# A change to a kernel

A Trainium2 kernel in raw Bass. Each change is traced through the code before it is run; then its result is given, and at the end why.

## The inputs

The reference program's inputs, by name, type and shape:

~~~text
L0_attn_dense: float32 [32, 256, 128]
L0_attn_adj_rows: int32 [16384]
L0_attn_adj_cols: int32 [16384]
L0_attn_adj_vals: float32 [16384]
L0_attn_wq: float32 [128, 32]
L0_attn_wk: float32 [128, 32]
L0_attn_wv_w: float32 [128, 128]
L0_attn_wv_b: float32 [128]
L0_attn_qkv_w: float32 [128, 1536]
L0_attn_out_w: float32 [512, 128]
L0_attn_out_b: float32 [128]
L0_attn_conv_w: float32 [8, 1, 33, 1]
L0_ffn_rhs: float32 [128, 128]
L1_attn_wq: float32 [128, 128]
L1_attn_bq: float32 [128]
L1_attn_wu: float32 [128, 128]
L1_attn_bu: float32 [128]
L1_ffn_router_w: float32 [128, 8]
L1_ffn_w0_kernel: float32 [8, 128, 688]
L1_ffn_w1_kernel: float32 [8, 128, 688]
L1_ffn_wo_kernel: float32 [8, 688, 128]
~~~

## The kernel

This version passes the check below. Parts that the changes do not touch are left out, as marked.

~~~python
from contextlib import ExitStack
import concourse.bass as bass
from concourse import mybir
F32 = mybir.dt.float32
BF16 = mybir.dt.bfloat16
I32 = mybir.dt.int32
ALU = mybir.AluOpType
ACT = mybir.ActivationFunctionType
AX = mybir.AxisListType
RMAX = bass.bass_isa.ReduceOp.max
RADD = bass.bass_isa.ReduceOp.add
P = 128
D = 128
NB, SEQ = 32, 256
TG = 8
NG = NB * SEQ // (TG * P)
# ... lines 17 to 30 left out
E, CAP = 8, 256
HID = 688
HBLK = -(-HID // P)
HMAIN = (HBLK - 1) * P
HLAST = HID - HMAIN
HALF = P // 2
AH, AD = 16, 8
AB = SEQ // AH
CT = 256
CB = CT // AB
NC = TG * P // CT
ARENA = 22272
KR = 6 * AD
PB = 8
NPC = TG * P // (PB * AB)
QT = 4 * AB
NQ = 2 * NPC
QUAD = AH * QT
DEPTH = 4
MROWS = 96
A_SCALE = float(D) ** -0.5
class Sems(dict):
    def __init__(self, make):
        super().__init__()
        self.make = make
# ... lines 56 to 58 left out
class Chain:
    def __init__(self, eng, sem, base):
        self.eng, self.sem, self.base, self.k = eng, sem, base, 0
    def step(self, ins):
        ins.then_inc(self.sem, 1)
        self.k += 1
    def wait(self):
        self.eng.wait_ge(self.sem, self.base + self.k)
    def link(self, ins):
        self.step(ins)
        self.wait()
def build(nc, ins, out):
    ctx = ExitStack()
    with ctx:
        def sb(name, shape, dt=F32):
            return ctx.enter_context(nc.sbuf_tensor(name, shape, dt))
        S = Sems(lambda name: ctx.enter_context(nc.semaphore(name)))
# ... lines 76 to 81 left out
        H = PS[:, 2:6, :]
        Y = PS[:, 6:8, :]
        X = sb("X", [P, NG * TG, D])
        W0 = sb("W0", [P, E, HMAIN])
        W1 = sb("W1", [P, E, HMAIN])
        WT = sb("WT", [P, E, HALF + HLAST])
# ... lines 88 to 115 left out
        def carve_small(shape):
            n = 1
            for v in shape:
                n *= v
            a = small[:, pos_small[0]:pos_small[0] + n]
            pos_small[0] += n
            if len(shape) == 2:
                a = a.rearrange("p (a b) -> p a b", a=shape[0])
            return a
        st = carve_small((TG, 6))
        lsum, ldif, lvs, lq, lvar, lstd, lrstd, lnmr = [carve_small((TG,)) for _ in range(8)]
        amax, qscale, qinv = [carve_small((TG,)) for _ in range(3)]
# ... lines 128 to 133 stand in the diff
        scf = carve_small((2, TG))
        off = carve_small((2 * (TG + 1), E)).rearrange("p (k t) e -> p k t e", k=2)
        cnt1 = carve_small((E,))
        gidx = [sb("gidx%d" % p, [P, 2, TG], I32) for p in range(2)]
        sidx = [sb("sidx%d" % p, [P, 2, TG], I32) for p in range(2)]
        AR = sb("AR", [P, ARENA])
        class Arena:
            def __init__(self, start):
                self.at = start
            def take(self, shape, dt=F32):
# ... lines 144 to 147 left out
                a = AR[:, self.at:self.at + words]
                self.at += words
                assert self.at <= ARENA, self.at
# ... lines 151 to 161 left out
        QP = ar.take((NPC, 3, 2 * QT), BF16)
        EX = Arena(ar.at).take((8, 512))
        hid = [ar.take((HBLK, CAP)) for _ in range(2)]
        gl = [ar.take((512,)) for _ in range(2)]
# ... lines 166 to 170 left out
        r1 = xn[:, :, :].rearrange("p a b -> p (a b)")
        xe = [ar.take((2, D)) for _ in range(2)]
        xeT = [ar.take((CAP,)) for _ in range(2)]
        ysb = ar.take((2, D))
        yT = ar.take((CAP,))
        yg = ar.take((2, TG, D))
# ... lines 177 to 207 left out
        ar.at = b_keep
# ... lines 209 to 233 left out
        QD = dram("QD", (NPC, 3, P, 2 * QT), BF16)
        KD = dram("KD", (NQ, 3, P, QT), BF16)
# ... lines 236 to 324 left out
        def q_dve(dve, n, g, l, rows, where):
# ... lines 326 to 338 left out
            def turned():
                dve.wait_ge(S["q_tr"], n + 1)
                dve.tensor_scalar(qT, side.bitcast(BF16), -QMAX, None, ALU.max).then_inc(S["q_qT"], 1)
            def scaled(h):
# ... lines 343 to 350 left out
                else:
                    xg = X[:, bass.ds(g * TG, TG), :]
                    dve.tensor_tensor(xg, xg, tmp[:, :, :], ALU.add).then_inc(S["x_done"], 1)
                    assert ch.k == Q_CH
            return quant, turned, lambda: scaled(0), lambda: scaled(1)
        def q_pool(pool, n, where):
            tmp, _, _, qI = where
            hold(pool, S["q_t"], TG * (n + 1))
            pool.tensor_scalar(qI, tmp[:, :, :], MAGIC, QMAX, ALU.subtract, ALU.min).then_inc(S["q_int"], 1)
        def q_pe(pe, n, where):
            _, side, qT, qI = where
            def turn():
                pe.wait_ge(S["q_int"], n + 1)
                yb = side.bitcast(BF16)
                for t in range(TG):
                    mm = pe.transpose(yb[:, t * P:(t + 1) * P], qI[:, t, :], identb[:, :])
                mm.then_inc(S["q_tr"], 1)
# ... lines 368 to 394 left out
        def e_dve(dve, n, g):
# ... lines 396 to 410 left out
            def add():
# ... lines 412 to 417 left out
                dve.tensor_tensor(xg, xg, tmp2, ALU.add).then_inc(S["x_done"], 1)
# ... lines 419 to 534 left out
        def table(p, g):
            if isinstance(g, int) and (p, g) in ((0, 0), (1, NG - 1)):
                return 1 - p
            return p
# ... lines 539 to 542 left out
        def scatter_pool(pool, p, g, before):
            tab = table(p, g)
            hold(pool, S["m_idx%d" % tab], filled(p, g))
            if before is not None:
                for b in range(2):
                    hold(pool, S["m_ld%d" % b], 16 * E // 2 * (before + 1))
            for k in range(2):
                for t in range(TG):
                    pool.indirect_dma_start(
                        XE[p], bass.IndirectOffsetOnAxis(ap=sidx[tab][:, k, t:t + 1], axis=0), xn[:, t, :], None,
                        bounds_check=E * CAP - 1, oob_is_err=False).then_inc(S["m_scatter%d" % p], 16)
        def gather_pool(pool, p, g, n, v):
            hold(pool, S["m_st"], LEAD + 16 * E * (n + 1))
            if not (isinstance(v, int) and v == 0):
                hold(pool, S["m_cmb"], v)
            for t in range(TG):
                for k in range(2):
                    pool.indirect_dma_start(
# ... lines 561 to 574 stand in the diff
                if lo == TG - 2:
                    i.then_inc(S["m_cmb"], 1)
                    dve.wait_ge(S["m_cmb"], v + 1)
                    dve.nop().then_inc(S["x_done"], 1)
            return [lambda lo=lo: part(lo) for lo in range(0, TG, 2)]
        NHP = HBLK // 2
        HP = E * NHP
        def whole(hp):
            return slice(0, 2 * CAP if hp + 1 < NHP else CAP)
        TAIL = slice(CAP, 2 * CAP)
        T0, T1 = slice(0, HLAST), slice(HALF, HALF + HLAST)
        def experts_dve(dve, n, beside):
            for e in range(E):
                for hp in range(NHP):
                    i = e * NHP + hp
                    beside(i)
                    if n is None:
                        continue
                    dve.wait_ge(S["m_gl"], HP * n + i + 1)
                    hf = hid[e % 2].rearrange("p a b -> p (a b)")[:, 2 * hp * CAP:2 * (hp + 1) * CAP]
                    cols = whole(hp)
                    ins = dve.tensor_tensor(hf[:, cols], gl[i % 2][:, cols], H[:, 2 * (i % 2) + 1, cols], ALU.mult)
# ... lines 597 to 660 stand in the diff
                for b in range(HBLK):
# ... lines 662 to 728 stand in the diff
            return min(NS, i + PB + 6, PB + 2 * (i + 1))
        SEP = scored(4)
        def slot_of(j):
            return next(i for i in range(NS) if scored(i) > j)
        def by_piece(v):
            return v.rearrange("p (c t) -> p c t", t=2 * QT)
        KP = [tmp[:, 0:TG // 2, :], tmp[:, TG // 2:, :], osb]
        KP = [v.rearrange("p a b -> p (a b)")[:, 0:TG * P // 2].bitcast(BF16) for v in KP]
        def queries(c, b):
            return QA[c % DEPTH].rearrange("p (g b t) -> p b g t", g=AH, b=PB)[:, b]
        def keys(c, rows, half, b):
            return KA[c % DEPTH][0:rows, b // 4, :].rearrange("p (h x j) -> p h j x", h=2, j=4)[:, half, b % 4, :]
        def afront_dve(dve, n, ch):
            dve.wait_ge(S["a_hi"], 2 * n + 2)
            ch.link(dve.tensor_tensor(by_piece(r1), by_piece(qTf), QP[:, :, 0, :], ALU.subtract))
            ch.link(dve.tensor_copy(QP[:, :, 1, :], by_piece(r1)))
            dve.tensor_tensor(QP[:, :, 2, :], by_piece(r1), QP[:, :, 1, :], ALU.subtract).then_inc(S["a_qp"], 1)
# ... lines 746 to 753 left out
        def afront_pe(pe, n, u):
            def half(h):
# ... lines 756 to 759 left out
                for k in range(2):
                    at = h * 512 + k * CT
                    mm = pe.matmul(SIDE[:, k * CT:(k + 1) * CT], wqT[:, :],
                                   xnT[:, at:at + CT].rearrange("p (j r t) -> p r j t", j=4, r=4),
# ... lines 764 to 766 left out
        def load_kq(sp, n, c):
            kr = KD[2 * c:2 * c + 2].rearrange("q a (d g) t -> (a d) q (g t)", g=AH)
            qr = QD[c].rearrange("a (d g) t -> (a d) (g t)", g=AH)
            for lo, hi, a in ((0, 24, 0), (24, 40, 0), (40, 48, 0)):
                sp.dma_start(KA[c % DEPTH][lo:hi, :, :], kr[a:a + hi - lo, :, :]
                             ).then_inc(S["a_kq%d" % (c % DEPTH)], 16)
# ... lines 773 to 788 stand in the diff
                hold(pool, S["a_od"], 64 * NC * n)
            for a in range(3):
                for r in range(2):
                    o = KP[a].rearrange("p (c r x j) -> p r c x j", r=2, x=AB, j=4)[:, r]
                    i = QP[:, :, a, r * QT:(r + 1) * QT].rearrange("p c (j t) -> p c t j", j=4)
                    k = pool.tensor_copy(o, i)
                    if r == 1:
                        k.then_inc(S["a_kp"], 1)
# ... lines 797 to 802 left out
        def attend_dve(dve, n, ch, beside):
            R = 2 * PB
            def values(c):
                dve.wait_ge(S["a_vt"], NPC * n + c + 1)
                if c >= 2:
                    dve.wait_ge(S["a_slot"], NS * n + PB * (c - 1) + 3)
                dve.tensor_copy(VA[c % 2].rearrange("p b h w -> p (b h) w")[:, :, 0:AD],
                                side_bank(c).rearrange("p (b d) -> p b d", d=AD)).then_inc(S["a_va"], 1)
            def maxima(c, b):
                if PB * c + b < SEP:
                    dve.wait_ge(S["a_s1"], SEP * n + PB * c + b + 1)
                else:
                    dve.wait_ge(S["a_slot"], NS * n + slot_of(PB * c + b) + 1)
# ... lines 816 to 832 left out
            done = PB
            for i in range(NS):
# ... lines 835 to 840 left out
                done = scored(i)
# ... lines 842 to 846 left out
        def attend_act(act, n, beside):
            def out(c, r):
                if 4 * c + r + 1 < NQ:
                    act.wait_ge(S["a_slot"], NS * n + 4 * (4 * c + r) + 7)
                else:
                    act.wait_ge(S["a_pv"], n + 1)
                if r == 0 and c >= 1:
                    act.wait_ge(S["a_od"], 64 * (NC * n + c))
                act.copy(osb[:, :, r * AB:(r + 1) * AB],
                         Y[:, r % 2, 0:256].rearrange("p (g t) -> p g t", g=AH)).then_inc(S["a_osb"], 1)
            for i in range(NS):
# ... lines 858 to 861 left out
                act.wait_ge(S["a_slot"], NS * n + i + 1)
# ... lines 863 to 867 left out
        def attend_pe(pe, n, beside, stored=None):
# ... lines 869 to 876 left out
            def scores(c, b):
                if b == 0:
                    pe.wait_ge(S["a_kq%d" % (c % DEPTH)], 16 * 9 * (NPC // DEPTH * n + c // DEPTH + 1))
# ... lines 880 to 894 left out
            def shifted(i):
                c, b = divmod(i, PB)
                o = H[:, 2 + i % 2, :]
                if i >= 2:
                    pe.wait_ge(S["a_ex"], NS * n + i - 1)
# ... lines 900 to 926 left out
            done = PB
            for i in range(NS):
# ... lines 929 to 934 left out
                done = scored(i)
                shifted(i)
                if c + 1 < NPC:
                    if li == 2:
                        if c == 0:
                            pe.wait_ge(S["m_ysb"], stored)
# ... lines 941 to 949 left out
        def attend_sp(sp, n, beside):
            for c in range(NC):
# ... lines 952 to 958 left out
                sp.wait_ge(S["a_osb"], 4 * (NC * n + c + 1))
# ... lines 960 to 963 left out
        def atail_sp(sp, n):
            sp.wait_ge(S["a_od"], 64 * NC * (n + 1))
# ... lines 966 to 968 left out
        def atail_dve(dve, n, g, ch):
# ... lines 970 to 979 left out
            def add(h):
# ... lines 981 to 984 left out
                if h == 1:
                    dve.wait_ge(S["a_add"], 2 * n + 2)
                    dve.nop().then_inc(S["x_done"], 1)
# ... lines 988 to 1012 left out
        def B(name, k=1):
            for sem, steps in B_STEPS.items():
# ... lines 1015 to 1288 left out
        def b_dve(dve):
# ... lines 1290 to 1328 left out
            dve.tensor_reduce(gmx[:, 1:2], cmx, AX.X, ALU.max).then_inc(B("gm")[0], 1)
# ... lines 1330 to 1371 left out
            with dve.Fori(0, PINV) as it:
                for a, (diag, ready, done) in enumerate(((7.0, "pv_p", "pv_u1"), (15.0, "pv_w", "pv_u2"),
                                                         (13.0, "pv_y", "pv_u3"))):
                    dve.wait_ge(S[ready], it + 1)
                    dve.scalar_tensor_tensor(U, ident2, diag, H[:, (0, 2, 3)[a], 0:2 * P].rearrange(
                        "p (a b) -> p a b", a=2), ALU.mult, ALU.subtract).then_inc(S[done], 1)
# ... lines 1378 to 1410 left out
        EXPERTS = (("m0", 0), ("m1", -2))
        SUMS = (("c1", -3), ("c0", 0))
        UPDATES = (("c1", -3), ("c0", 0), ("a", -1), ("e", 2), ("q", 2))
        FIRST, LOOP, LAST = -2, 3, NG + 2
        class Round:
            def __init__(self, i, r=None):
                self.i, self.r = i, r
            def has(self, d):
                return self.r is not None or 0 <= self.i + d < NG
            def g(self, d):
                return self.i + d if self.r is None else self.r + (self.i + d)
            def run(self, seq, kind, back=0):
                n = 0
                for j in range(FIRST, self.i - back + 1):
                    for name, d in seq:
                        if j == self.i - back and name == kind:
                            return n if self.r is None else self.r * len(seq) + n
# ... lines 1428 to 1436 stand in the diff
            def put(self, *pairs):
# ... lines 1438 to 1449 stand in the diff
            with eng.Fori(0, NG - 2 - LOOP) as r:
                one(Round(LOOP, r))
            for i in range(NG - 2, LAST + 1):
                one(Round(i))
        def r1_beside(R):
            if R.has(-2):
                return "m0" if R.r is not None or R.i < NG else "attention" if R.i == NG else "round before"
        NEXT = Round(NG + 1)
        def late(slot):
            return 9 + slot * 2 // 3
        def round_dve(dve):
            def r1(R):
                g = R.g(-2)
                ln = ln_dve(dve, L_MAIN + R.run(NORMS, "r1"), g)
# ... lines 1464 to 1496 stand in the diff
                    ta = atail_dve(dve, n, n, ch)
                    b.put((2, ta[6]), (4, ta[0]), (4, ta[1]), (5, ta[2]), (5, ta[3]), (7, ta[4]), (9, ta[5]))
                if R.has(2):
                    ge = R.g(2)
                    le = ln_dve(dve, L_MAIN + R.run(NORMS, "e"), ge)
# ... lines 1502 to 1504 left out
                    b.put((0, le[0]), (1, le[1]), (2, le[2]), (9, ee[0]), (10, ee[1]), (12, ee[2]), (13, ee[3]),
                          (13, lambda: hold(dve, S["x_done"], NG + R.run(UPDATES, "e") + 1)),
                          (13, lq_[0]), (14, lq_[1]), (15, lq_[2]), (18, qq[0]), (20, qq[1]), (21, qq[2]), (22, qq[3]))
                if R.has(0):
                    g = R.g(0)
                    la = ln_dve(dve, L_MAIN + R.run(NORMS, "a"), g)
                    b.put((3, lambda: hold(dve, S["x_done"], NG + R.run(UPDATES, "c0") + 1)),
                          (3, la[0]), (4, la[1]), (6, la[2]),
                          (19, lambda: afront_dve(dve, g, Chain(dve, S["a_ch"], g * A_CH))))
                if R.i == NG:
# ... lines 1515 to 1521 stand in the diff
                g = R.g(-2)
                ln = ln_act(act, L_MAIN + R.run(NORMS, "r1"), g)
# ... lines 1524 to 1536 stand in the diff
                    t0 = turn_act(act, R.run(TURNS, "r0"))
                    b.put((10, lr[0]))
                    if R.has(-2):
                        b.put((16, lambda: hold(act, S["m_scatter1"], 256 * (R.g(-2) + 1))))
                    elif R.i == 0:
# ... lines 1542 to 1554 stand in the diff
                    ta = turn_act(act, R.run(TURNS, "a"))
                    fa = afront_act(act, g)
                    b.put((5, la[0]))
                    if R.has(1):
                        b.put((7, lambda: hold(act, S["m_scatter0"], 256 * (R.g(1) + 1))))
                    b.put(*zip((7, 7, 8, 8), la[1:]), (12, ta[0]), (14, ta[1]), (15, fa[0]), (18, fa[1]))
                if R.has(2):
# ... lines 1562 to 1566 left out
                    if R.has(0):
                        b.put((6, lambda: hold(act, S["m_cmb"], R.run(SUMS, "c0") + 1)))
                    b.put((1, le[0]), *zip((3, 3, 4, 4), le[1:]), (6, te[0]), (7, te[1]),
                          (10, ee[0]), (11, ee[1]), (11, ee[2]), (14, lq_[0]),
                          (16, lambda: act.wait_ge(S["e_fin"], ge + 1)), *zip((16, 16, 17, 17), lq_[1:]))
# ... lines 1572 to 1578 stand in the diff
                u = R.run(TURNS, "r1")
# ... lines 1580 to 1604 stand in the diff
                    ta = atail_pe(pe, n)
                    b.put((6, ta[0]), (8, ta[1]))
                if R.has(2):
                    ge = R.g(2)
                    te = e_turn_pe(pe, L_MAIN + R.run(NORMS, "e"), ge)
                    ee = e_pe(pe, ge)
                    qq = q_pe(pe, NG + ge, ROUND_Q)
                    b.put((5, te[0]), (6, te[1]), (8, ee[0]), (9, ee[1]), (20, qq[0]), (21, qq[1]), (22, qq[2]))
                if R.has(0):
                    g, u = R.g(0), R.run(TURNS, "a")
                    tr = turn_pe(pe, L_MAIN + R.run(NORMS, "a"), u)
                    fa = afront_pe(pe, g, u)
                    if R.has(-1):
                        b.put((11, lambda: pe.wait_ge(S["a_add"], 2 * n + 2)))
                    b.put((11, tr[0]), (13, tr[1]), (15, fa[0]), (17, fa[1]))
                if n is not None and R.has(-2):
# ... lines 1621 to 1627 stand in the diff
            pool.wait_ge(S["q_int"], NG + 1)
            ch = Chain(pool, S["a_ones"], 0)
            for k in range(DEPTH):
                for tile in (KA[k].rearrange("p g t -> p (g t)"), QA[k]):
                    f = tile.bitcast(F32)
# ... lines 1633 to 1638 left out
            assert ch.k == ONES
        def round_pool(pool):
            def one(R):
                def settled():
                    if R.has(1):
                        hold(pool, S["x_done"], NG + R.run(UPDATES, "q", 1) + 1)
                if R.has(-2) and R.i == NG + 1:
                    scatter_pool(pool, 1, R.g(-2), R.run(EXPERTS, "m1", 1))
                if R.has(-3):
                    settled()
                    gather_pool(pool, 1, R.g(-3), R.run(EXPERTS, "m1", 1), R.run(SUMS, "c1"))
                if R.has(-2) and R.i != NG + 1:
                    scatter_pool(pool, 1, R.g(-2), R.run(EXPERTS, "m1", 1) if R.has(-3) else None)
                if R.has(0) and R.i != 0:
                    settled()
                    gather_pool(pool, 0, R.g(0), R.run(EXPERTS, "m0"), R.run(SUMS, "c0"))
                if R.has(1):
                    scatter_pool(pool, 0, R.g(1), R.run(EXPERTS, "m0") if R.has(0) else None)
                if R.i == 0:
                    settled()
                    gather_pool(pool, 0, 0, 0, 0)
                if R.has(2):
                    e_pool(pool, R.g(2))
                if R.has(0):
                    afront_pool(pool, R.g(0))
                if R.i == FIRST:
                    ones_pool(pool)
# ... lines 1666 to 1671 stand in the diff
                    def store(g=g):
# ... lines 1673 to 1694 stand in the diff
        def _(sp):
            for name in ("x_load", "lm_cp", "m_st"):
                sp.sem_inc(S[name], LEAD)
            sp.sem_inc(S["ed_mm"], DEEP)
            with sp.Fori(0, NG) as g:
                sp.wait_ge(S["x_load"], LEAD + 16 * g)
                sp.dma_start(X[:, bass.ds(g * TG, TG), :], xin[:, bass.ds(g * TG, TG), :]).then_inc(S["x_load"], 16)
# ... lines 1702 to 1712 left out
        def _(pool):
# ... lines 1714 to 1763 left out
            for p in range(2):
                pool.dma_start(XE[p].rearrange("(s p) d -> p s d", p=P),
                               xnT[:, 0:D].rearrange("p (s d) -> p s d", s=1).broadcast_to(
                                   [P, E * CAP // P, D])).then_inc(S["xe0"], 16)
# ... lines 1768 to 1775 left out
        def _(act):
            for o, i in flat:
                act.dma_start(o, i, allow_slow_non_contiguous=True).then_inc(S["flat"], 16)
            act.dma_start(tmp[:, 0, :], ins["L0_ffn_rhs"]).then_inc(S["rhs"], 16)
            act.dma_start(er, ins["L0_attn_adj_rows"].rearrange("(p j) -> p j", p=P)).then_inc(S["edge_ld"], 16)
            act.dma_start(ecl, ins["L0_attn_adj_cols"].rearrange("(p j) -> p j", p=P)).then_inc(S["edge_ld"], 16)
            act.dma_start(ev, ins["L0_attn_adj_vals"].rearrange("(p j) -> p j", p=P)).then_inc(S["edge_ld"], 16)
# ... lines 1783 to 1815 left out
        def _(dve):
# ... lines 1817 to 1874 left out
        def _(pe):
# ... lines 1876 to 1922 left out
~~~

## The check

Each version is built for the chip and then run in the instruction-level simulator with its race detector on. The run must end, and the outputs must be finite and agree with the reference within bounds. A version can fail by a data race, a semaphore race, a deadlock, NaN or inf, wrong values, a read of memory that it has not written, or a refusal by the build. The simulator fills memory that was never written with NaN and refuses most reads of bytes that still belong to an earlier tile.

## Change 1, to the kernel above

~~~diff
--- before.py
+++ after.py
@@ -128,6 +128,7 @@
         mxl, sml, rcl = [carve_small((TG,)) for _ in range(3)]
         e18 = carve_small((2, TG))
         gate = [carve_small((2, TG)) for _ in range(2)]
+        gate1 = carve_small((2, TG))
         sel = carve_small((2, TG))
         keep = carve_small((2, TG))
         slot = carve_small((2, TG))
@@ -561,14 +562,19 @@
                         yg[:, k, t, :], None, YE[p],
                         bass.IndirectOffsetOnAxis(ap=gidx[table(p, g)][:, k, t:t + 1], axis=0),
                         bounds_check=E * CAP - 1, oob_is_err=False).then_inc(S["m_gather%d" % (t // 2)], 16)
+        def gates_dve(dve, g):
+            dve.tensor_copy(gate1, gate[table(1, g)]).then_inc(S["m_gate"], 1)
         def combine_dve(dve, p, g, v):
+            gates = gate1 if p else gate[table(0, g)]
             def part(lo):
+                if p and lo == 0:
+                    dve.wait_ge(S["m_gate"], g + 1)
                 dve.wait_ge(S["m_gather%d" % (lo // 2)], 64 * (v + 1))
                 for k in range(2):
                     for t in range(lo, lo + 2):
                         if k == 1:
                             dve.wait_ge(S["c_ch"], 8 * v + t + 1)
-                        i = dve.scalar_tensor_tensor(X[:, g * TG + t, :], yg[:, k, t, :], gate[table(p, g)][:, k, t:t + 1],
+                        i = dve.scalar_tensor_tensor(X[:, g * TG + t, :], yg[:, k, t, :], gates[:, k, t:t + 1],
                                                      X[:, g * TG + t, :], ALU.mult, ALU.add)
                         if k == 0:
                             i.then_inc(S["c_ch"], 1)
@@ -597,64 +603,68 @@
                     if hp + 1 == NHP:
                         ins = dve.tensor_tensor(hf[T1, TAIL], gl[i % 2][T1, TAIL], H[T1, 2 * (i % 2), TAIL], ALU.mult)
                     ins.then_inc(S["m_hid"], 1)
-        def experts_act(act, n, beside):
+        def steps(stages):
+            live = [(p, n, e) for p, n, _ in stages if n is not None for e in range(E)]
+            k = 0
+            for p, n, beside in stages:
+                for e in range(E):
+                    for hp in range(NHP):
+                        yield p, n, e, hp, k, live[k + 1] if n is not None and k + 1 < len(live) else None, beside
+                    k += n is not None
+        def experts_act(act, stages, w):
             def turned(e):
-                if e == 0:
-                    act.wait_ge(S["m_xt"], n + 1)
                 act.copy(xeT[e % 2], PS[:, 0, 0:CAP]).then_inc(S["m_xeT"], 1)
-            def across(e):
-                if e >= E - 2:
-                    act.wait_ge(S["m_y"], 2 * n + e - (E - 2) + 1)
-                if e == E - 1:
-                    act.wait_ge(S["m_yu"], 2 * n + 1)
+            def across():
                 act.copy(yT, Y[:, 0, 0:CAP]).then_inc(S["m_yt"], 1)
-            def store(p, e):
-                if e >= E - 2:
-                    act.wait_ge(S["m_yu"], 2 * n + e - (E - 2) + 1)
+            def store(p, n, e):
                 act.wait_ge(S["m_st"], LEAD + 16 * (E * n + e))
                 act.copy(ysb.rearrange("p a b -> p (a b)"), PS[:, 0, CAP:2 * CAP]).then_inc(S["m_ysb"], 1)
                 act.wait_ge(S["m_ysb"], E * n + e + 1)
                 act.dma_start(YE[p][e * CAP:(e + 1) * CAP, :].rearrange("(s p) d -> p s d", p=P),
                               ysb).then_inc(S["m_st"], 16)
-            p = beside.p
-            for e in range(E):
-                for hp in range(NHP):
-                    i = e * NHP + hp
-                    beside(i)
-                    if n is None:
-                        continue
-                    if i == 0:
-                        turned(0)
-                    act.wait_ge(S["m_h"], HP * n + i + 1)
-                    if i >= 2:
-                        act.wait_ge(S["m_hid"], HP * n + i - 1)
-                    cols = whole(hp)
-                    ins = act.activation(gl[i % 2][:, cols], H[:, 2 * (i % 2), cols], ACT.Gelu_apprx_tanh)
-                    if hp + 1 == NHP:
-                        ins = act.activation(gl[i % 2][T1, TAIL], H[T0, 2 * (i % 2), TAIL], ACT.Gelu_apprx_tanh)
-                    ins.then_inc(S["m_gl"], 1)
-                    if hp == 0 and e >= 2:
-                        across(e - 2)
-                    if hp == 0 and e + 1 < E:
-                        turned(e + 1)
-                    if hp + 1 == NHP and e >= 2:
-                        store(p, e - 2)
-            if n is not None:
-                for e in range(E - 2, E):
-                    across(e)
-                    store(p, e)
-        def experts_pe(pe, n, beside):
-            def turn(e):
+            done = []
+            for p, n, e, hp, k, follows, beside in steps(stages):
+                i = e * NHP + hp
+                beside(i)
+                if n is None:
+                    continue
+                if k == 0 and hp == 0:
+                    act.wait_ge(S["m_xt"], w + 1)
+                    turned(e)
+                act.wait_ge(S["m_h"], HP * n + i + 1)
+                if i >= 2 or not isinstance(n, int) or n > 0:
+                    act.wait_ge(S["m_hid"], HP * n + i - 1)
+                cols = whole(hp)
+                ins = act.activation(gl[i % 2][:, cols], H[:, 2 * (i % 2), cols], ACT.Gelu_apprx_tanh)
+                if hp + 1 == NHP:
+                    ins = act.activation(gl[i % 2][T1, TAIL], H[T0, 2 * (i % 2), TAIL], ACT.Gelu_apprx_tanh)
+                ins.then_inc(S["m_gl"], 1)
+                if hp == 0 and k >= 2:
+                    across()
+                if hp == 0 and follows:
+                    turned(e + 1)
+                if hp + 1 == NHP:
+                    if k >= 2:
+                        store(*done[k - 2])
+                    done.append((p, n, e))
+            for t, item in enumerate(done[-2:]):
+                act.wait_ge(S["m_y"], 2 * w + t + 1)
+                if t == 1:
+                    act.wait_ge(S["m_yu"], 2 * w + 1)
+                across()
+                act.wait_ge(S["m_yu"], 2 * w + t + 1)
+                store(*item)
+        def experts_pe(pe, stages, w):
+            def turn(n, e):
                 pe.wait_ge(S["m_ld%d" % (e % 2)], 16 * (E // 2 * n + e // 2 + 1))
-                if e >= 1:
+                if e >= 1 or not isinstance(n, int) or n > 0:
                     pe.wait_ge(S["m_xeT"], E * n + e)
                 if e >= 4 or not isinstance(n, int) or n > 0:
-                    pe.wait_ge(S["m_ysb"], E * n + max(e - 3, 0))
+                    pe.wait_ge(S["m_ysb"], E * n + e - 3)
                 for s in range(2):
                     mm = pe.transpose(PS[:, 0, s * P:(s + 1) * P], xe[e % 2][:, s, :], ident[:, :])
-                if e == 0:
-                    mm.then_inc(S["m_xt"], 1)
-            def second(e):
+                return mm
+            def second(n, e):
                 pe.wait_ge(S["m_hid"], HP * n + (e + 1) * NHP)
                 if e >= 1 or not isinstance(n, int) or n > 0:
                     pe.wait_ge(S["m_yt"], E * n + e)
@@ -662,67 +672,67 @@
                     rows = slice(0, P) if b + 1 < HBLK else T1
                     mm = pe.matmul(Y[:, 0, 0:CAP], WO[rows, e, b, :], hid[e % 2][rows, b, :],
                                    start=(b == 0), stop=(b == HBLK - 1))
-                if e >= E - 2:
-                    mm.then_inc(S["m_y"], 1)
-            def back(e):
+                return mm
+            def back(n, e, ahead):
                 pe.wait_ge(S["m_yt"], E * n + e + 1)
-                pe.wait_ge(S["m_xeT"], E * n + min(e + 4, E))
+                pe.wait_ge(S["m_xeT"], E * n + e + ahead)
                 if e >= 1 or not isinstance(n, int) or n > 0:
                     pe.wait_ge(S["m_ysb"], E * n + e)
                 for s in range(2):
                     mm = pe.transpose(PS[:, 0, CAP + s * P:CAP + (s + 1) * P], yT[:, s * P:(s + 1) * P], ident[:, :])
-                if e >= E - 2:
-                    mm.then_inc(S["m_yu"], 1)
-            for e in range(E):
-                for hp in range(NHP):
-                    i = e * NHP + hp
-                    beside(i)
-                    if n is None:
-                        continue
-                    if i == 0:
-                        turn(0)
-                    if hp == 0 and e + 1 < E:
-                        turn(e + 1)
-                    if hp == 0:
-                        pe.wait_ge(S["m_xeT"], E * n + e + 1)
-                    if i >= 2:
-                        pe.wait_ge(S["m_hid"], HP * n + i - 1)
-                    for w, b0 in ((W0, 2 * (i % 2)), (W1, 2 * (i % 2) + 1)):
-                        for b in range(2 if hp + 1 < NHP else 1):
-                            hb = 2 * hp + b
-                            mm = pe.matmul(H[:, b0, b * CAP:(b + 1) * CAP], w[:, e, hb * P:(hb + 1) * P],
-                                           xeT[e % 2], start=True, stop=True)
-                    if hp + 1 == NHP:
-                        mm = pe.matmul(H[0:HALF + HLAST, 2 * (i % 2), TAIL], WT[:, e, :], xeT[e % 2],
-                                       start=True, stop=True)
-                    mm.then_inc(S["m_h"], 1)
-                    if hp == 1 and e >= 2:
-                        back(e - 2)
-                if n is not None and e >= 1:
-                    second(e - 1)
-            if n is not None:
-                back(E - 2)
-                second(E - 1)
-                back(E - 1)
-        def load_xe(sp, p, n, e):
-            if e == 2:
-                sp.wait_ge(S["m_xt"], n + 1)
-            elif e > 2:
-                sp.wait_ge(S["m_h"], HP * n + (e - 3) * NHP + 1)
-            elif not isinstance(n, int) or n > 0:
+                return mm
+            done = []
+            for p, n, e, hp, k, follows, beside in steps(stages):
+                i = e * NHP + hp
+                beside(i)
+                if n is None:
+                    continue
+                if k == 0 and hp == 0:
+                    if not isinstance(n, int) or n > 0:
+                        pe.wait_ge(S["m_ysb"], E * n)
+                    turn(n, e).then_inc(S["m_xt"], 1)
+                if hp == 0 and follows:
+                    turn(*follows[1:])
+                if hp == 0:
+                    pe.wait_ge(S["m_xeT"], E * n + e + 1)
+                if i >= 2 or not isinstance(n, int) or n > 0:
+                    pe.wait_ge(S["m_hid"], HP * n + i - 1)
+                for w0, b0 in ((W0, 2 * (i % 2)), (W1, 2 * (i % 2) + 1)):
+                    for b in range(2 if hp + 1 < NHP else 1):
+                        hb = 2 * hp + b
+                        mm = pe.matmul(H[:, b0, b * CAP:(b + 1) * CAP], w0[:, e, hb * P:(hb + 1) * P],
+                                       xeT[e % 2], start=True, stop=True)
+                if hp + 1 == NHP:
+                    mm = pe.matmul(H[0:HALF + HLAST, 2 * (i % 2), TAIL], WT[:, e, :], xeT[e % 2],
+                                   start=True, stop=True)
+                mm.then_inc(S["m_h"], 1)
+                if hp == 1 and k >= 2:
+                    back(*done[k - 2], 4 if follows else 3)
+                if hp + 1 == NHP:
+                    done.append((n, e))
+                    if k >= 1:
+                        mm = second(*done[k - 1])
+            if done:
+                mm.then_inc(S["m_y"], 1)
+                back(*done[-2], 2).then_inc(S["m_yu"], 1)
+                second(*done[-1]).then_inc(S["m_y"], 1)
+                back(*done[-1], 1).then_inc(S["m_yu"], 1)
+        def load_xe(sp, p, n, e, k, w):
+            if k == 2:
+                sp.wait_ge(S["m_xt"], w + 1)
+            elif k > 2 or not isinstance(n, int) or n > 0:
                 sp.wait_ge(S["m_h"], HP * n + (e - 3) * NHP + 1)
             sp.dma_start(xe[e % 2], XE[p][e * CAP:(e + 1) * CAP, :].rearrange("(s p) d -> p s d", p=P)
                          ).then_inc(S["m_ld%d" % (e % 2)], 16)
-        def experts_open_sp(sp, p, g, n):
-            if n is not None:
-                sp.wait_ge(S["m_scatter%d" % p], 256 * (g + 1))
-                load_xe(sp, p, n, 0)
-                load_xe(sp, p, n, 1)
-        def experts_sp(sp, p, n, beside):
+        def experts_open_sp(sp, p, g, n, k, w):
+            sp.wait_ge(S["m_scatter%d" % p], 256 * (g + 1))
+            load_xe(sp, p, n, 0, k, w)
+            load_xe(sp, p, n, 1, k + 1, w)
+        def experts_sp(sp, p, n, beside, k, w):
             for e in range(E):
                 beside(e)
                 if n is not None and e >= 2:
-                    load_xe(sp, p, n, e)
+                    load_xe(sp, p, n, e, k + e, w)
         A_CH = 2 + NPC * 4 + 4
         NS = NC * CB
         def scored(i):
@@ -773,16 +783,23 @@
             for lo, hi, a in ((0, 8, 0), (8, 16, 0), (16, 24, 0), (24, 32, 8), (32, 40, 8), (40, 48, 16)):
                 sp.dma_start(QA[c % DEPTH][lo:hi, :], qr[a:a + hi - lo, :]).then_inc(S["a_kq%d" % (c % DEPTH)], 16)
         def afront_sp(sp, n):
-            sp.wait_ge(S["a_qp"], n + 1)
-            sp.dma_start(QD.rearrange("c a p t -> p (c a) t"), QP.rearrange("p c a t -> p (c a) t")
-                         ).then_inc(S["a_qd"], 16)
-            sp.wait_ge(S["a_kp"], 3 * (n + 1))
-            for a in range(3):
-                sp.dma_start(KD[:, a].rearrange("q p t -> p q t"), KP[a].rearrange("p (q t) -> p q t", t=QT)
+            for part in afront_parts(sp, n):
+                part()
+        def afront_parts(sp, n):
+            def images():
+                sp.wait_ge(S["a_qp"], n + 1)
+                sp.dma_start(QD.rearrange("c a p t -> p (c a) t"), QP.rearrange("p c a t -> p (c a) t")
                              ).then_inc(S["a_qd"], 16)
-            sp.wait_ge(S["a_qd"], 64 * (n + 1))
-            for c in range(DEPTH):
-                load_kq(sp, n, c)
+                sp.wait_ge(S["a_kp"], 3 * (n + 1))
+                for a in range(3):
+                    sp.dma_start(KD[:, a].rearrange("q p t -> p q t"), KP[a].rearrange("p (q t) -> p q t", t=QT)
+                                 ).then_inc(S["a_qd"], 16)
+            def pieces(lo):
+                if lo == 0:
+                    sp.wait_ge(S["a_qd"], 64 * (n + 1))
+                for c in range(lo, lo + 2):
+                    load_kq(sp, n, c)
+            return images, lambda: pieces(0), lambda: pieces(2)
         def afront_pool(pool, n):
             hold(pool, S["a_qp"], n + 1)
             if not isinstance(n, int) or n > 0:
@@ -1428,9 +1445,11 @@
                         n += 0 <= j + d < NG
             def heavy(self, kind, d):
                 return self.run(EXPERTS, kind) if self.has(d) else None
+            def after(self):
+                return Round(self.i + 1, self.r)
         class Beside:
-            def __init__(self, p=None):
-                self.at, self.p = {}, p
+            def __init__(self):
+                self.at = {}
             def __call__(self, slot):
                 for f in self.at.get(slot, ()):
                     f()
@@ -1438,12 +1457,11 @@
                 for slot, f in pairs:
                     self.at.setdefault(slot, []).append(f)
         FIRST_SCORES = [4 + 2 * b for b in range(PB + 2)]
-        def hasten(R, heavy, light):
-            if R.i != 0:
-                return light
-            for slot in sorted(light.at):
-                heavy.put(*((slot * HP // NS, f) for f in light.at[slot]))
-            return Beside()
+        def hasten(R, heavy, lights):
+            if R.i == 0:
+                light = lights(R)
+                for slot in sorted(light.at):
+                    heavy.put(*((slot * HP // NS, f) for f in light.at[slot]))
         def rounds(eng, one):
             for i in range(FIRST, LOOP):
                 one(Round(i))
@@ -1464,33 +1482,42 @@
                 rt = route_dve(dve, table(1, g), g, R.run(ROUTES, "r1"))
                 return [(0, lambda: hold(dve, S["x_done"], NG + R.run(UPDATES, "a", 1) + 1)),
                         (0, ln[0]), (1, ln[1]), (3, ln[2]), *zip((11, 14, 15, 16, 18, 19, 20, 21), rt)]
-            def one(R):
-                if R.i == 0:
-                    dve.wait_ge(S["a_ones"], ONES)
+            def lights(R):
                 b = Beside()
-                if r1_beside(R) == "m0":
-                    b.put(*r1(R))
-                if R.has(-3):
-                    cc = combine_dve(dve, 1, R.g(-3), R.run(SUMS, "c1"))
-                    b.put((7, cc[0]), (8, cc[1]), (9, cc[2]), (10, cc[3]))
-                n = R.g(-1) if R.has(-1) else None
-                ch = None if n is None else Chain(dve, S["a_ch"], n * A_CH + 2)
-                if n is not None:
-                    b.put(*zip(FIRST_SCORES, attend_dve(dve, n, ch, None)))
-                m0, b = b, Beside()
                 if R.has(1):
                     g = R.g(1)
                     lr = ln_dve(dve, L_MAIN + R.run(NORMS, "r0"), g)
                     rt = route_dve(dve, table(0, g), g, R.run(ROUTES, "r0"))
                     b.put((8, lambda: hold(dve, S["x_done"], NG + R.run(UPDATES, "q", 1) + 1)),
                           (8, lr[0]), (9, lr[1]), (11, lr[2]), *zip((26, 28, 36, 38, 41, 42, 44, 45), rt))
-                b = hasten(R, m0, b)
+                return b
+            def heavy(R):
+                b = Beside()
+                if R.i == 0:
+                    b.put((0, lambda: dve.wait_ge(S["a_ones"], ONES)))
+                if R.has(-3):
+                    cc = combine_dve(dve, 1, R.g(-3), R.run(SUMS, "c1"))
+                    b.put((0, lambda: gates_dve(dve, R.g(-3))),
+                          *zip((14, 15, 16, 17) if R.has(0) else (7, 8, 9, 10), cc))
+                    if r1_beside(R) == "m0":
+                        b.put((15, lambda: dve.wait_ge(S["m_gate"], R.g(-3) + 1)))
+                if r1_beside(R) == "m0":
+                    b.put(*r1(R))
+                if R.has(-1):
+                    n = R.g(-1)
+                    ch = Chain(dve, S["a_ch"], n * A_CH + 2)
+                    b.put(*zip(FIRST_SCORES, attend_dve(dve, n, ch, None)))
+                hasten(R, b, lights)
+                return b
+            def one(R):
+                n = R.g(-1) if R.has(-1) else None
+                ch = None if n is None else Chain(dve, S["a_ch"], n * A_CH + 6)
+                b = lights(R) if R.i != 0 else Beside()
                 if R.has(0):
                     cc = combine_dve(dve, 0, R.g(0), R.run(SUMS, "c0"))
                     b.put((32, cc[0]), (33, cc[1]), (34, cc[2]), (35, cc[3]))
                 if r1_beside(R) == "attention":
                     b.put(*r1(R))
-                experts_dve(dve, R.heavy("m0", 0), m0)
                 attend_dve(dve, n, ch, b)
                 b = Beside()
                 if R.has(-1):
@@ -1515,7 +1542,9 @@
                     b.put(*((late(slot), f) for slot, f in r1(NEXT)))
                 experts_dve(dve, R.heavy("m1", -2), b)
                 if n is not None:
-                    assert ch.k == A_CH - 2
+                    assert ch.k == A_CH - 6
+                N = R.after()
+                experts_dve(dve, N.heavy("m0", 0), heavy(N))
             rounds(dve, one)
         def round_act(act):
             def r1(R):
@@ -1524,13 +1553,8 @@
                 tr = turn_act(act, R.run(TURNS, "r1"))
                 return [(2, ln[0]), *zip((4, 4, 5, 5), ln[1:]), (7, tr[0]), (9, tr[1]),
                         (12, lambda: route_act(act, R.run(ROUTES, "r1")))]
-            def one(R):
-                if R.i == 0:
-                    act.wait_ge(S["a_ones"], ONES)
-                b = Beside(0)
-                if r1_beside(R) == "m0":
-                    b.put(*r1(R))
-                m0, b = b, Beside()
+            def lights(R):
+                b = Beside()
                 if R.has(1):
                     g = R.g(1)
                     lr = ln_act(act, L_MAIN + R.run(NORMS, "r0"), g)
@@ -1542,13 +1566,22 @@
                         b.put((16, lambda: hold(act, S["m_scatter0"], 256)))
                     b.put(*zip((16, 17, 18, 19), lr[1:]), (21, t0[0]), (23, t0[1]),
                           (27, lambda: route_act(act, R.run(ROUTES, "r0"))))
-                b = hasten(R, m0, b)
+                return b
+            def heavy(R):
+                b = Beside()
+                if R.i == 0:
+                    b.put((0, lambda: act.wait_ge(S["a_ones"], ONES)))
+                if r1_beside(R) == "m0":
+                    b.put(*r1(R))
+                hasten(R, b, lights)
+                return b
+            def one(R):
+                b = lights(R) if R.i != 0 else Beside()
                 if r1_beside(R) == "attention":
                     b.put(*r1(R))
-                experts_act(act, R.heavy("m0", 0), m0)
                 n = R.g(-1) if R.has(-1) else None
                 attend_act(act, n, b)
-                b = Beside(1)
+                b = Beside()
                 if R.has(0):
                     g = R.g(0)
                     la = ln_act(act, L_MAIN + R.run(NORMS, "a"), g)
@@ -1572,7 +1605,8 @@
                 if R.i == NG:
                     b.put((late(4), lambda: hold(act, S["m_scatter1"], 256 * (NG - 1))))
                     b.put(*((late(slot), f) for slot, f in r1(NEXT)))
-                experts_act(act, R.heavy("m1", -2), b)
+                N = R.after()
+                experts_act(act, [(1, R.heavy("m1", -2), b), (0, N.heavy("m0", 0), heavy(N))], R.g(1))
             rounds(act, one)
         def round_pe(pe):
             def r1(R):
@@ -1580,25 +1614,29 @@
                 tr = turn_pe(pe, L_MAIN + R.run(NORMS, "r1"), u)
                 rt = route_pe(pe, u, R.run(ROUTES, "r1"))
                 return [(6, tr[0]), (8, tr[1]), (10, rt[0]), (17, rt[1])]
-            def one(R):
+            def lights(R):
                 b = Beside()
-                if r1_beside(R) == "m0":
-                    b.put(*r1(R))
-                n = R.g(-1) if R.has(-1) else None
-                if n is not None:
-                    if R.has(1):
-                        b.put((FIRST_SCORES[0], lambda: pe.wait_ge(S["x_done"], NG + R.run(UPDATES, "q", 1) + 1)))
-                    b.put(*zip(FIRST_SCORES, attend_pe(pe, n, None)))
-                m0, b = b, Beside()
                 if R.has(1):
                     g = R.g(1)
                     t0 = turn_pe(pe, L_MAIN + R.run(NORMS, "r0"), R.run(TURNS, "r0"))
                     rt = route_pe(pe, R.run(TURNS, "r0"), R.run(ROUTES, "r0"))
                     b.put((20, t0[0]), (22, t0[1]), (24, rt[0]), (40, rt[1]))
-                b = hasten(R, m0, b)
+                return b
+            def heavy(R):
+                b = Beside()
+                if r1_beside(R) == "m0":
+                    b.put(*r1(R))
+                if R.has(-1):
+                    if R.has(1):
+                        b.put((FIRST_SCORES[0], lambda: pe.wait_ge(S["x_done"], NG + R.run(UPDATES, "q", 1) + 1)))
+                    b.put(*zip(FIRST_SCORES, attend_pe(pe, R.g(-1), None)))
+                hasten(R, b, lights)
+                return b
+            def one(R):
+                n = R.g(-1) if R.has(-1) else None
+                b = lights(R) if R.i != 0 else Beside()
                 if r1_beside(R) == "attention":
                     b.put(*r1(R))
-                experts_pe(pe, R.heavy("m0", 0), m0)
                 attend_pe(pe, n, b, E * R.run(EXPERTS, "m1"))
                 b = Beside()
                 if R.has(-1):
@@ -1621,7 +1659,8 @@
                     pe.wait_ge(S["a_osb"], 4 * NC * (n + 1))
                 if R.i == NG:
                     b.put(*((late(slot), f) for slot, f in r1(NEXT)))
-                experts_pe(pe, R.heavy("m1", -2), b)
+                N = R.after()
+                experts_pe(pe, [(1, R.heavy("m1", -2), b), (0, N.heavy("m0", 0), heavy(N))], R.g(1))
             rounds(pe, one)
         ONES = 4 * DEPTH + 2 * 3
         def ones_pool(pool):
@@ -1666,6 +1705,7 @@
             rounds(pool, one)
         def round_sp(sp):
             def one(R):
+                w, n1 = R.g(1), R.heavy("m1", -2)
                 b = Beside()
                 if R.has(-3):
                     g = R.g(-3)
@@ -1673,22 +1713,30 @@
                         sp.wait_ge(S["x_done"], NG + R.run(UPDATES, "c1") + 1)
                         sp.dma_start(xout[:, bass.ds(g * TG, TG), :],
                                      X[:, bass.ds(g * TG, TG), :]).then_inc(S["out"], 16)
-                    b.put((5, store))
-                experts_sp(sp, 0, R.heavy("m0", 0), b)
-                b = Beside()
+                    b.put((0, store))
                 if R.has(-2):
-                    b.put((NC - 1 if R.i == NG else 1, lambda: experts_open_sp(sp, 1, R.g(-2), R.heavy("m1", -2))))
+                    b.put((NC - 1 if R.i == NG else 1, lambda: experts_open_sp(sp, 1, R.g(-2), n1, 0, w)))
                 attend_sp(sp, R.g(-1) if R.has(-1) else None, b)
                 b = Beside()
                 if R.has(-1):
                     b.put((3, lambda: atail_sp(sp, R.g(-1))))
-                experts_sp(sp, 1, R.heavy("m1", -2), b)
-                if R.has(1):
-                    experts_open_sp(sp, 0, R.g(1), R.run(EXPERTS, "m0", -1))
+                experts_sp(sp, 1, n1, b, 0, w)
+                N = R.after()
+                n0 = N.heavy("m0", 0)
+                if n0 is not None:
+                    experts_open_sp(sp, 0, N.g(0), n0, 0 if n1 is None else E, w)
+                b = Beside()
                 if R.has(0):
                     if R.i == 0:
                         sp.wait_ge(S["a_ones"], ONES)
-                    afront_sp(sp, R.g(0))
+                    front = afront_parts(sp, R.g(0))
+                    if n1 is None or n0 is None:
+                        for part in front:
+                            part()
+                    else:
+                        b.put(*zip((3, 4, 5), front))
+                if n0 is not None:
+                    experts_sp(sp, 0, n0, b, 0 if n1 is None else E, w)
             rounds(sp, one)
         nload = len(flat)
         @block.sync
~~~

### Trace

1. Hunks in order.
   - `gate1`: a [P,2,TG] carve of 16 words in `small`.
   - `gates_dve`: copies `gate[table(1,g)]` to `gate1` and increments the new semaphore `m_gate`. `combine_dve` reads `gate1` for p=1.
   - `experts_act`, `experts_pe`: now one pipeline over two stages, m1 of round R then m0 of round R+1. They touch PS bank 0, H, Y, xeT, yT, hid, gl and m_xt, m_y, m_yu, m_ysb, m_yt, m_xeT, m_hid.
   - `load_xe`, `experts_open_sp`, `experts_sp`: gain k and w.
   - `afront_sp`: split into three parts.
   - `Round.after`, `Beside`, `hasten`; the DVE, ACT and PE rounds gain `lights` and `heavy`. c1 moves from slots 7..10 to 14..17 when `R.has(0)`.
   - SP: the store moves to attend slot 0; afront parts sit at e=3,4,5 of m0.

2. Constants: NG=8, NHP=3, HP=24, NPC=8, A_CH=38. Rounds run -2..10, with the Fori covering 3..5.

3. Is `after()` right in the Fori? It gives `Round(4, r)`, real rounds 4..6. `heavy` asks for offsets -3..1 only, and 6+1=7<8, so the unconditional `has` is true. `run` adds `r*len(seq)`, which needs rounds 4 and 5 full; e and q at d=2 reach 7. The int rounds then resume at 6, whose m0 the last trip emitted, and emit m0 of 7. Nothing is skipped or doubled. At the ends, heavy(11) is empty and heavy(-2) held nothing.

4. `steps`: with m1 (n) and m0 (n+1), `live` has 16 entries. E=8 and HP=24 are even, so the parities of `xe`, `hid`, `gl` and H continue across k=7→8. `EXPERTS` orders m0(R), m1(R), m0(R+1), so the two n are consecutive.

5. m_xt, m_y, m_yu against w=R.g(1). The first live round is -1 with w=0: one m_xt, two m_y, two m_yu. Rounds 0..9 each have a live stage, w=1..10, so `w+1` and `2*w+t+1` match. `mm.then_inc(S["m_y"],1)` takes `mm` from the final `second(*done[k-1])`, which is done[-2]; the last `second` carries the other.

6. Bank 0 at a seam, with G=E*n+e. `turn` of index G+1 waits m_xeT≥G+1 (index G copied) and m_ysb≥G-2. The last `back` was of index G-3, and its store makes m_ysb G-2. `back` of G-2 waits m_xeT≥G+2, so the copy of G+1 has left the bank. At k=15, `3` gives G+1, all copies. A fresh pipeline waits `m_ysb` E*n first. No two engines meet in bank 0 here.

7. Does ACT still know that `second` and `back` ended, with m_y waited only in the tail? `across()` of k-2 follows the wait on m_h(k,0), issued after `second(k-2)` at the end of k-1. `store` of k-2 follows m_h(k,2), issued after `back` at hp 1. The Trainium skill's TensorE page states that MATMULs start and complete in program order, so both hold.

8. H, gl, hid across the seam. m0 i=0 waits m_hid≥HP*n-1, which is m1's i=22 in the same banks; i=1 waits HP*n. `hid[0]` at k=8 is written after m_gl, which follows m_h(8,0), which follows `second` of k=6. `yT` is overwritten at k after m_h(k,0), which follows `back(k-3)`.

9. `load_xe` at the seam: k=8 waits m_h HP*n-8, index 5's first product, after `turn` of index 6 read `xe[0]`. k=9 likewise waits for index 6, and k=10 for index 7. Standing alone, k=0 with n>0 uses the same numbers on the previous batch, and k=2 uses m_xt. A new load on a parity follows the PE's wait for the old one, so no m_ld increment is ambiguous.

10. Can PE at m1 slot 21 deadlock, since `turn` of k=8 now needs m0's first load? That needs m_scatter0 for g(1). Pool reaches `scatter_pool(0, ...)` after gathers that need m0(R)'s stores and routes in R's attention. ACT already holds m_scatter0 at m1 slot 7. SP gets there after load k=7, needing m_h of index 4 only. No cycle.

11. SP afront parts. At e=3 they wait a_qp (DVE m1 slot 19) and a_kp (Pool after that). `pieces(0)` at e=4 comes after load e=3 (m_h i=0), and `pieces(2)` after load e=4 (m_h i=3). PE's first scores at slot 4 need a_kq of c=0, which needs nothing past PE slot 0. Rounds 0 and 1 (n1 None) issue the parts at once, as does 7 (n0 None). KD and QD are read back only after `a_qd` 64*(n+1).

12. `gate1`: copy in slot 0 of heavy(R), read at 14..17 after `m_gate` g+1, with g counting 0..7 in order. The next route writes `gate` at slot 15 or later behind the added `m_gate` wait, if its write is in rt[2] or after; the route body is left out. Round 8's route in attention follows c1's own m_gate wait. `table(1,7)`=0 is an int in heavy(10), so the copy reads `gate[0]`, where NEXT's route wrote.

13. Can the route overwrite `gidx[1]` before the gathers of c1 end? c1 parts at 14..17 wait all four m_gather. The route parts after 16 are at 18..21, and PE's second route part is at 17. Indices need the counts, so their writing plausibly falls in 18..21; the lines are unseen.

14. c1's gather needs m1's last store, now in m0 at slot 5 on ACT. DVE waits at slot 14, and ACT slot 5 needs only DVE slots up to 4. Each store waits `m_st` for its predecessor, so Pool's LEAD+16*E*(n+1) cannot be met early by an m0 store. x_done for c1 comes at slot 17; the DVE and PE holds shown before it in m0 name earlier updates.

15. SP's store at attend slot 0 waits c1's x_done, which heavy(R) posted. In round 10, `attend_sp` has n None; round 9 already relied on slot 1 being called so.

16. Chain: heavy uses base +2 and attention base +6, with the assert A_CH-6=32. NPC*4+4=36 less 4 for piece 0 gives 32. The first scores' steps are unseen but consistent with 4 per piece.

17. `small`: the printed carves total 424 words, and 440 after. The allocation is unseen; 424 is not a round size, so slack is likely. The copy is plain F32 SBUF to SBUF.

18. Weighing: no certain fault. The riskiest new access is bank 0 across the seam, closed by `pe.wait_ge(S["m_xeT"], E * n + e + ahead)` and the m_ysb waits. What remains is unseen: the route's write slots, the small allocation and the chain count. The forecast is a pass; the next likeliest result is a race on `gidx` or `gate`.

Verdict before the run: it passes the check (chance of passing: 77 in 100).

### Result

The version deadlocked.

~~~text
DeadlockException: Deadlock detected!
simulate(): machine quiescent with 52 timeline(s) still parked — deadlock:
  core 0 I-1005: parked on SemWait { wait: SyncWait { sync_type: semaphore, id: 126, ant_name: Some("x_done"), wait_mode: sem_ge_imm, wait_value: Some(45), wait_reg: None }, receive_overhead_ns: 0 }
  core 0 I-13530: parked on SemWait { wait: SyncWait { sync_type: semaphore, id: 145, ant_name: Some("m_gather0"), wait_mode: sem_ge_imm, wait_value: Some(896), wait_reg: None }, receive_overhead_ns: 7 }
  core 0 I-23113: parked on SemWait { wait: SyncWait { sync_type: semaphore, id: 225, ant_name: Some("a_mx"), wait_mode: sem_ge_imm, wait_value: Some(451), wait_reg: None }, receive_overhead_ns: 29 }
[cut]
~~~

## Trying a fix

The cut message parks `m_gather0` at 896 = 64*14, so v=13: `c1` of round 8, on the DVE in `heavy(8)` slot 7. `x_done` 45 = NG+36+1 is SP's store behind it. `a_mx` 451 = 64*7+3 is the third maximum of attention 7, due at DVE slot 8; its waiter is likely the PE. Round 8 has no m0, so `c1` falls to 7..10. Its gathers need round 7's last m1 stores, which ACT makes after `m_y` and `m_yu` from the PE's tail. The merged `experts_pe` reaches that tail only after `heavy(8)`, including first scores up to slot 22, which need DVE maxima: a cycle. The line `else (7, 8, 9, 10)` ignores the late tail. One repair puts the sums after the last first maximum; slot 23 does so and leaves the pipeline whole.

~~~diff
--- before.py
+++ after.py
@@ -1499,5 +1499,5 @@
                     cc = combine_dve(dve, 1, R.g(-3), R.run(SUMS, "c1"))
                     b.put((0, lambda: gates_dve(dve, R.g(-3))),
-                          *zip((14, 15, 16, 17) if R.has(0) else (7, 8, 9, 10), cc))
+                          *zip((14, 15, 16, 17) if R.has(0) else (23, 23, 23, 23), cc))
                     if r1_beside(R) == "m0":
                         b.put((15, lambda: dve.wait_ge(S["m_gate"], R.g(-3) + 1)))
~~~

All ten first maxima now precede the gather wait, so the PE can finish its scores and tail, ACT can store and Pool can gather. Rounds 9 and 10 have no first scores and only move the sums within the same span. The order of `x_done` among the updates is unchanged, and slot 23 is the last that `experts_dve` visits. A race or deadlock in rounds 8 to 10, hidden until now, remains the main risk; a pass is likelier. Chance of passing: 77 in 100.

The patched version passed the check.

The run confirms that the wait cycle is gone; the patched version was not run on a chip. The patch cures the fault by order: `c1` now follows the first maxima. That these are done by slot 22, like the "third maximum of attention 7", rests on the left-out list of `attend_dve`, and that the PE is the waiter on `a_mx` rests on left-out lines of `attend_pe`. The try's count, "All ten first maxima", is not shown either: `FIRST_SCORES` has ten slots, but `zip` may use fewer, and the printed `done = PB` starts the main loop from eight. It gives up the earlier sums of rounds 8 to 10, though rounds 9 and 10 have no first scores; draining `experts_pe` before an absent stage's side work is another place.

## Why change 1 failed

A pipeline's drain must not stand behind side work that itself needs what the drain releases. This follows from the kernel's own waits. Before the change each call of `experts_pe` and `experts_act` ended with its own tail, so m1 was drained before the next round's side work began. A chip would hang too (not run): the Trainium skill's page on debugging hangs lists unsatisfiable semaphore waits as a cause.

The trace in hindsight. Step 14 went wrong. "c1's gather needs m1's last store, now in m0 at slot 5 on ACT" holds only when m0 of the same round is live. It then noted only slot 14, though the diff prints `(14, 15, 16, 17) if R.has(0) else (7, 8, 9, 10)`. The second arm, taken in rounds 8 to 10, was never traced for this wait. Step 12's "read at 14..17" and step 14's "x_done for c1 comes at slot 17" are false for those rounds in the same way: there the sums sit at 7 to 10. There ACT meets `if n is None: continue` after `beside(i)`, and the store falls to `for t, item in enumerate(done[-2:])` after every slot.

Step 3 called heavy(11) empty but did not list heavy(8), which on PE holds the first scores ahead of `if done:`. Step 10's "No cycle" covered only a live m0. Step 7 holds, but neither it nor any other step asked what runs before the tail. So step 18's list of what could still fail left out a deadlock.

The counts in steps 5, 9, 16 and 17 recount correctly. Step 17's inference of slack from 424 not being a round number proves nothing.

To carry over. When two pipelined stages are joined and the drain moves after both, trace the rounds where the second stage is absent: its side work still runs before the drain, and any of it that needs the drain's stores can close a wait cycle.
